# A change to a kernel

A Trainium2 kernel in raw Bass. Each change is traced through the code before it is run; then its result is given, and at the end why.

## The inputs

The reference program's inputs, by name, type and shape:

~~~text
L0_attn_x: float32 [1, 4096, 512]
L0_attn_w_qkv: float32 [1536, 512]
L0_attn_w_out: float32 [512, 512]
L0_attn_w_c1: float32 [128, 512]
L0_attn_w_c2: float32 [1, 128]
L0_ffn_w_gate: int8 [512, 2048]
L0_ffn_w_up: int8 [512, 2048]
L0_ffn_w_down: int8 [2048, 512]
L0_ffn_s_gate: float32 [2048]
L0_ffn_s_up: float32 [2048]
L0_ffn_s_down: float32 [512]
~~~

## The kernel

This version passes the check below. Parts that the changes do not touch are left out, as marked.

~~~python
from contextlib import ExitStack
import concourse.bass as bass
from concourse import mybir
F32 = mybir.dt.float32
F16 = mybir.dt.float16
BF16 = mybir.dt.bfloat16
I32 = mybir.dt.int32
ALU = mybir.AluOpType
ACT = mybir.ActivationFunctionType
AX = mybir.AxisListType
P = 128
EMB = 512
HEADS = 16
HEAD_DIM = EMB // HEADS
HALF = HEAD_DIM // 2
WINDOW = 64
# ... lines 17 to 19 left out
KC = EMB // P
TILE = 512
NB = TILE // P
HG = 4
NG = HEADS // HG
STEPS = NB * NG
X1_SCALE = 2.0 ** 10
PROB_BITS = 14
MASKED = -(2.0 ** 120)
EXPONENT_BITS = 0x7F800000
assert STEPS == INTER // P and WINDOW * 2 == P
def done(kind, instruction, steps=1):
    instruction.then_inc(kind[0], steps)
def wait(kind, eng, tile, n):
    sem, per_tile = kind
    value = tile * per_tile + (n + 1)
    if isinstance(value, int) and value <= 0:
        return
    eng.wait_ge(sem, value)
def free_view(ap, dims, offset=0):
    return bass.AP(ap.tensor, ap.offset + offset, [list(ap.ap[0])] + [list(d) for d in dims])
def build(nc, x, xT, w_qkvT, w_outT, w_gate, w_up, w_down, s_gate, s_up, s_down, rope, mask_mid, mask_first, unit,
# ... lines 42 to 47 left out
    with ctx:
        def sb(name, shape, dt):
            return ctx.enter_context(nc.sbuf_tensor(name, shape, dt))
        def sem(name):
            return ctx.enter_context(nc.semaphore(name))
# ... lines 53 to 78 left out
        qkT = sb("qkT", [P, 2 * NB + 1, HEADS, P], F16)
        v_own = sb("v_own", [P, NB, HEADS, 2, HEAD_DIM], F16)
        v_cross = sb("v_cross", [P, NB + 1, HEADS, 2, HEAD_DIM], F16)
        probs = sb("probs", [P, 2, HG, P], F32)
        row_sum = sb("row_sum", [P, 2, HG], F32)
# ... lines 84 to 86 left out
        inv_sum = sb("inv_sum", [P, 2, HG], F32)
# ... lines 88 to 97 left out
        x_rows = qkT[:, 0:2, :, :].rearrange("p s h c -> p (s h c)").bitcast(F32).rearrange("p (b n) -> p b n", b=NB)
# ... lines 99 to 101 left out
        split_flat = [fuse[:, :, :, :].rearrange("p s a t -> p (s a t)")[:, at * 2 * TILE:at * 2 * TILE + 2 * HEADS * P]
                      for at in SPLIT_AT]
        qk_split = [flat.rearrange("p (z h r d) -> p z h r d", z=2, h=HEADS, r=4) for flat in split_flat]
        x1_split = qkT[:, 2:4, :, :].rearrange("p s h c -> p (s h c)").rearrange("p (b z n) -> p b z n", b=NB, z=2)
        o_rows = v_own[:, :, :, :, :].rearrange("p b h z d -> p (b h z d)").bitcast(F32)\
            .rearrange("p (b n) -> p b n", b=NB)
        def halves(rows):
            return rows.bitcast(F16).rearrange("p (z h c) -> p z h c", z=2, h=HG)
        xT_slots = [halves(xT_sb[:, i, :, :].rearrange("p k t -> p (k t)")) for i in range(NB)]
        y_slots = [halves(y[:, i, :]) for i in range(2)]
        wu_slots = [wu[:, i, 0:2 * HG * P].rearrange("p (z h c) -> p z h c", z=2, h=HG) for i in range(2)]
# ... lines 113 to 120 left out
        S_BANKS, O_BANK = (4, 6, 5), 7
# ... lines 122 to 126 left out
        DOWN_BANKS = (5, 7)
        def ev(name, per_tile):
            return sem(name), per_tile
        v_done = ev("v_done", NB)
        qk_done = ev("qk_done", NB)
        scores_done = ev("scores_done", STEPS)
        pv_done = ev("pv_done", STEPS)
        gate_done = ev("gate_done", STEPS)
        up_done = ev("up_done", STEPS)
        down_done = ev("down_done", NB)
        proj_done = ev("proj_done", NB)
        v_high = ev("v_high", NB)
        qk_high = ev("qk_high", 4 * NB)
        fuse_high = ev("fuse_high", STEPS)
        exp_done = ev("exp_done", STEPS)
        probs_high = ev("probs_high", STEPS)
        tanh_done = ev("tanh_done", STEPS)
        x1_high = ev("x1_high", NB)
        k_carried = ev("k_carried", 1)
        tables_scaled = ev("tables_scaled", 1)
        rope_read = ev("rope_read", NB)
        rope_done = ev("rope_done", NB)
        qk_low = ev("qk_low", NB)
        max_done = ev("max_done", STEPS)
        bias_done = ev("bias_done", STEPS)
        gated = ev("gated", STEPS)
        fused = ev("fused", STEPS)
        fuse_low = ev("fuse_low", STEPS)
        sum_inverted = ev("sum_inverted", STEPS)
        probs_ready = ev("probs_ready", STEPS)
        probs_low = ev("probs_low", STEPS)
        v_low = ev("v_low", NB)
        o_kept = ev("o_kept", STEPS // 2)
        down_read = ev("down_read", NB)
        ln2_chain = ev("ln2_chain", 4 * NB)
        y_ready = ev("y_ready", NB)
        proj_read = ev("proj_read", NB)
        ln1_chain = ev("ln1_chain", 3 * NB)
        x1_ready = ev("x1_ready", NB)
        x1_low = ev("x1_low", NB)
        x1_moved = ev("x1_moved", NB)
        rstd2 = ev("rstd2", NB)
        rstd1 = ev("rstd1", NB)
        xmax_found = ev("xmax_found", 1)
        xmax_spread = ev("xmax_spread", 1)
        scale_chain = ev("scale_chain", 8)
# ... lines 173 to 179 stand in the diff
        passed = sem("passed")
        tables_in = sem("tables_in")
        rows_in = sem("rows_in")
        first_rows_in = sem("first_rows_in")
        y_moved = [sem(f"y_moved{i}") for i in range(2)]
        wout_in, wffn_in, const_in, sdown_in = sem("wout_in"), sem("wffn_in"), sem("const_in"), sem("sdown_in")
        wq_even_in = [sem(f"wq_even_in{k}") for k in range(KC)]
        wq_odd_in, wv_in = sem("wq_odd_in"), sem("wv_in")
        setup = sem("setup")
        SETUP_MAXIMA = KC + 1 + NB + 2
        pool_setup = sem("pool_setup")
        v_setup = sem("v_setup")
        v_spread = sem("v_spread")
        V_SETUP_STEPS = 9
        next_xT_in = sem("next_xT_in")
        consts_ready = sem("consts_ready")
        sdown_scaled = sem("sdown_scaled")
        fuse_inverted = sem("fuse_inverted")
        raw_const = y[:, :, :].rearrange("p a n -> p (a n)")
# ... lines 199 to 206 stand in the diff
            wait(x1T_in[half], eng, f, 31)
        def wait_xT(eng, a, j):
            wait(xT_in[j], eng, a, 15)
        def qk_banks(j, ffn):
            even, odd = (2 * (j % 2), 2 * (j % 2) + 1) if ffn else FIRST_QK_BANKS[j]
            return bank32[even], bank32[odd]
        def v_bank(j, ffn):
            return bank32[(V_BANKS if ffn else FIRST_V_BANKS)[j]]
        def proj_bank(j, ffn):
            return bank32[j if ffn else FIRST_PROJ_BANKS[j]]
        def s_bank(s, ffn):
            return bank32[S_BANKS[s % 3] if ffn or s >= 3 else FIRST_S_BANKS[s]]
        def split_place(s, ffn):
            return xT_slots[s % 2] if ffn else (y_slots + wu_slots)[s % 4]
        def probsT_place(s, ffn):
            return (xT_slots[2:] + y_slots)[s % 4] if ffn else x1_slots[s % NB]
        def wait_probsT(eng, a, s, ffn):
            if ffn:
                wait(probsT_in[s % 4], eng, a - 1, 16 * (s // 4 + 1) - 1)
            else:
                eng.wait_ge(first_probsT_in[s % NB], 16 * (s // NB + 1))
        def wait_v_cross(eng, a, j):
            wait(v_cross_in[j], eng, a, 31)
# ... lines 230 to 235 left out
        def low_operands(j, i, ffn):
            z, odd = i // 2, i % 2
            part = slice(odd * HALF, (odd + 1) * HALF)
            twice = slice(2, 4) if z == 0 else slice(1, 4, 2)
            exact = free_view(rope_place(j, ffn)[2 * odd], [[HALF, HEADS], [0, 2], [1, HALF]], z * EMB // 2)
            high = free_view(qk_split[j % 2][:, z, 0, 0, part], [[P, HEADS], [0, 2], [1, HALF]])
            return qk_split[j % 2][:, z, :, twice, part], exact, high
        def probs_place(s, ffn):
            if ffn or s % 4 < 2:
                return probs[:, s % 2, :, :]
            return ffn_tmp[:, s % 2, :].rearrange("p (h c) -> p h c", h=HG)
        def bodies(eng, first, body):
            first()
            with eng.Fori(1, NT - 1) as t:
# ... lines 250 to 254 left out
        def _(sp):
            def load_xT(a, j, ffn=True):
                wait(*((pv_done, sp, a - 1, STEPS - 1) if ffn else (v_done, sp, a - 1, j)))
                src = xT.rearrange("(k p) s -> p k s", p=P)[:, :, bass.ds(a * TILE + j * P, P)]
                sp.dma_start(xT_sb[:, j, :, :], src).then_inc(xT_in[j][0], 16)
            def load_tables(a):
                wait(rope_read, sp, a - 1, NB - 1)
                src = rope[bass.ds(a * TILE, TILE), :].rearrange("(b p) c -> p b c", p=P)
                sp.dma_start(tables[:, :, :, :].rearrange("p b c i -> p b (c i)"), src).then_inc(tables_in, 16)
            def turn_qk(a, j):
                if j == 2 and not (isinstance(a, int) and a == 0):
                    for half in range(2):
                        wait_x1T(sp, a - 1, half)
                        sp.sem_inc(passed, 1)
                if j < 2:
                    wait(x1_moved, sp, a - 1, 2 * j + 1)
                    sp.sem_inc(passed, 1)
                wait(qk_low, sp, a, j)
                sp.sem_inc(passed, 1)
# ... lines 274 to 287 stand in the diff
                    sp.dma_start(v_cross[part, b, :, :, :].rearrange("p h z d -> p (h z d)"),
                                 v_own[part, j, :, :, :].rearrange("p h z d -> p (h z d)")).then_inc(v_cross_in[j][0], 16)
            def load_rows(a, j):
                if j == 0:
                    wait(scores_done, sp, a, 2 * NG - 1)
                sp.dma_start(x_rows[:, j, :], x[bass.ds(a * TILE + j * P, P), :]).then_inc(rows_in, 16)
            def turn_probs(a, s, ffn):
                wait(pv_done, sp, a, s - 4)
                sp.sem_inc(passed, 1)
                if ffn and s in (2, 3):
                    sp.wait_ge(y_moved[s - 2], ((a - 1) * (NB // 2) + 1) * 16)
                    sp.sem_inc(passed, 1)
                wait(probs_low, sp, a, s)
                sp.sem_inc(passed, 1)
                sp.dma_start_transpose(probsT_place(s, ffn).rearrange("p z h c -> p (z h) c"),
                                       split_place(s, ffn).rearrange("p z h c -> p (z h c)"))\
                    .then_inc(probsT_in[s % 4][0] if ffn else first_probsT_in[s % NB], 16)
            def turn_x1(f, j):
                wait(x1_low, sp, f, j)
                sp.sem_inc(passed, 1)
                sp.dma_start_transpose(x1T[:, :, :, j * P:(j + 1) * P].rearrange("p z k t -> p (z k) t"),
                                       x1_split[:, j, :, :].rearrange("p z n -> p (z n)")).then_inc(x1T_in[j // 2][0], 16)
            w_src = w_qkvT.rearrange("(k p) n -> p k n", p=P)
            load_xT(0, 0)
            for k in range(KC):
                sp.dma_start(wqkv[:, k, 0:EMB], w_src[:, k, 0:EMB]).then_inc(wq_even_in[k], 16)
            load_xT(0, 1)
            sp.dma_start(wqkv[:, :, EMB:2 * EMB], w_src[:, :, EMB:2 * EMB]).then_inc(wq_odd_in, 16)
            for src, dst in ((s_gate, s_raw[:, 0:STEPS]), (s_up, s_raw[:, STEPS:2 * STEPS])):
                sp.dma_start(dst, src).then_inc(const_in, 16)
            for j in range(2, NB):
                load_xT(0, j)
            load_tables(0)
            sp.dma_start(wqkv[:, :, 2 * EMB:], w_src[:, :, 2 * EMB:]).then_inc(wv_in, 16)
            sp.dma_start(next_xT.rearrange("p (k s) -> p k s", k=KC),
                         xT.rearrange("(k p) s -> p k s", p=P)[:, :, TILE:2 * TILE]).then_inc(next_xT_in, 16)
            sp.dma_start(sdown[:, :], s_down.to_broadcast([P, EMB])).then_inc(sdown_in, 16)
            sp.dma_start(wout[:, :, :], w_outT.rearrange("(k p) n -> p k n", p=P)).then_inc(wout_in, 16)
# ... lines 326 to 355 stand in the diff
                        turn_probs(a, s, ffn)
                        if s < 2:
                            cross_v(a, NB - 2 + s)
                        if 0 <= s - (2 * NG - 2) < NB:
                            load_rows(a, s - (2 * NG - 2))
                    if more:
                        for j in range(NB):
                            load_xT(a + 1, j)
                        load_tables(a + 1)
            bodies(sp, first, body)
        @block.gpsimd
        def _(pool):
            pool.memset(half_power[:, :], -0.5).then_inc(pool_setup, 1)
            pool.wait_ge(setup, SETUP_MAXIMA)
            pool.partition_all_reduce(power[:, 0:2], largest[:, 0:2], P, bass.bass_isa.ReduceOp.absmax)\
                .then_inc(pool_setup, 1)
            pool.wait_ge(v_setup, 3)
            pool.partition_all_reduce(power[:, 2:5], largest[:, 2:5], P, bass.bass_isa.ReduceOp.absmax)\
                .then_inc(v_spread, 1)
            def split_probs(a, s, ffn):
                wait(probs_high, pool, a, s)
                place = split_place(s, ffn)
                done(probs_low, pool.tensor_tensor(place[:, 1, :, :], probs_place(s, ffn), place[:, 0, :, :],
                                                   ALU.subtract))
            def split_fuse(f, s):
                wait(fuse_high, pool, f, s)
                done(fuse_low, pool.tensor_tensor(fuse[:, s, 1, :], ffn_tmp[:, s % 2, :], fuse[:, s, 0, :],
                                                  ALU.subtract))
            def spread_maximum(a):
                wait(xmax_found, pool, a - 1, 0)
                pool.sem_inc(passed, 1)
                done(xmax_spread, pool.partition_all_reduce(power[:, 0:1], largest[:, 0:1], P,
                                                            bass.bass_isa.ReduceOp.absmax))
            def keep_x1(a, j, ffn):
# ... lines 390 to 400 stand in the diff
                pool.tensor_tensor(place[0], place[0], place[1], ALU.subtract)
                done(rope_done, pool.tensor_tensor(place[2], place[2], place[3], ALU.add))
            def invert_deviation1(a, j):
                i = j % 2
                wait(ln1_chain, pool, a, 3 * j + 2)
                done(rstd1, pool.tensor_tensor(rstd[:, i:i + 1], mean_var[:, i, 1:2], half_power[:, :], ALU.pow))
# ... lines 407 to 429 stand in the diff
                wait(x1_moved, pool, a, NB - 1)
                pool.sem_inc(passed, 1)
                wait(qk_low, pool, a, NB - 1)
                pool.dma_start(wd[:, :, :], w_down.rearrange("(s p) n -> p s n", p=P)).then_inc(wffn_in, 16)
# ... lines 434 to 440 stand in the diff
                        split_probs(a, s - 1, ffn)
                    if s:
                        split_fuse(f, s - 1)
                if attn:
                    split_probs(a, STEPS - 1, ffn)
                split_fuse(f, STEPS - 1)
                if attn:
                    for j in range(NB):
                        invert_deviation1(a, j)
                    if more:
                        spread_maximum(a)
                for j in range(NB):
                    i = 2 + j % 2
                    wait(ln2_chain, pool, f, 4 * j + 3)
# ... lines 455 to 460 stand in the diff
            def product(dst, pairs):
                for i, (lhsT, rhs) in enumerate(pairs):
                    last = pe.matmul(dst, lhsT, rhs, start=(i == 0), stop=(i == len(pairs) - 1))
                return last
            def qkv(j, part, dst, parts=range(KC)):
                cols = slice(part * EMB, (part + 1) * EMB)
                for k in parts:
                    last = pe.matmul(dst, xT_sb[:, j, k, :], wqkv[:, k, cols], start=(k == 0), stop=(k == KC - 1))
                return last
            def project_even(a, j, ffn, early=False, parts=range(KC)):
                wait_xT(pe, a, j)
                if parts[0]:
                    pass
                elif early:
                    wait(*((v_low, pe, a - 1, 2) if j == 0 else (proj_read, pe, a - 1, 0)))
                elif ffn:
# ... lines 477 to 479 left out
                even, _ = qk_banks(j, ffn)
                for k in parts:
# ... lines 482 to 484 left out
            def project_odd(a, j, ffn, early=False, parts=range(KC)):
                if parts[0] == 0 and early:
                    wait(*((v_low, pe, a - 1, 2) if j == 0 else (proj_read, pe, a - 1, 1)))
                if j == 0 and not ffn:
                    pe.wait_ge(wq_odd_in, 16)
                last = qkv(j, 1, qk_banks(j, ffn)[1], parts)
                if parts[-1] == KC - 1:
                    done(qk_done, last)
            def project_v(a, j, ffn, parts=range(KC)):
                if parts[0]:
# ... lines 495 to 506 left out
                last = qkv(j, 2, v_bank(j, ffn), parts)
                if parts[-1] == KC - 1:
                    done(v_done, last)
            def scores(a, s, ffn):
                b, g = s // NG, s % NG
                dst = s_bank(s, ffn)
                if not ffn:
                    if s == 0:
                        pe.wait_ge(consts_ready, 1)
                    elif s < 3:
                        wait(rope_read, pe, a, 1)
                    elif s in (4, 5):
                        wait(rope_read, pe, a, 2)
                    elif s >= 3:
                        wait(probs_ready, pe, a, s - 3)
                    mask = mask_start if s < NG else mask_tile
                    for quarter in range(4):
# ... lines 524 to 530 stand in the diff
                    wait(k_carried, pe, a, 0)
                if ffn and s >= 3:
                    wait(probs_ready, pe, a, s - 3)
                elif ffn:
                    wait(v_low, pe, a, s)
                for h in range(HG):
                    head = HG * g + h
                    k_block = qkT[:, 2 * NB - 1 - b, head, :]
                    k_first = free_view(k_block, [[HEADS * P + WINDOW, 2], [1, WINDOW]])
                    for quarter, keys in enumerate((k_first, k_first, k_block, k_block)):
                        rows = slice(quarter * P // 4, (quarter + 1) * P // 4)
                        last = pe.matmul(dst[rows, h * P:(h + 1) * P], qkT[:, b, head, rows], keys,
                                         start=ffn, stop=ffn or h == HG - 1)
                done(scores_done, last)
            def weigh_v(a, s, ffn):
                b, g = s // NG, s % NG
# ... lines 547 to 550 left out
                if s == 0:
                    wait(v_low, pe, a, NB - 1 if ffn else 0)
# ... lines 553 to 555 left out
                for half, v in ((0, v_cross), (1, v_own)):
                    for z in range(2):
                        for h in range(HG):
                            weights = free_view(probsT_place(s, ffn)[:, 0, h, half * WINDOW:(half + 1) * WINDOW],
                                                [[HG * P, 2], [1, WINDOW]])
                            last = pe.matmul(dst[h * HEAD_DIM:(h + 1) * HEAD_DIM, half * P:(half + 1) * P],
                                             v[:, b, HG * g + h, z, :], weights, start=(z == 0), stop=(z == 1))
                done(pv_done, last)
            def inner(w, s, dst, rows=slice(0, TILE)):
                cols = slice(s * P, (s + 1) * P)
                return product(dst[:, rows], [(w[:, k, cols], x1T[:, z, k, rows]) for k in range(KC) for z in range(2)])
            def project_o(a, j, ffn):
# ... lines 568 to 572 left out
                else:
                    wait(*((rope_read, pe, a, NB - 1), (v_low, pe, a, NB - 1), (probs_ready, pe, a, STEPS - 3),
                           (probs_ready, pe, a, STEPS - 2))[j])
                done(proj_done, product(proj_bank(j, ffn), [(o_rows[:, j, k * P:(k + 1) * P], wout[:, k, :]) for k in range(KC)]))
            def down(f, j, attn):
                if j >= 2:
                    wait(down_read, pe, f, j - 2)
                elif attn:
# ... lines 581 to 583 left out
                rows = slice(j * P, (j + 1) * P)
                for s in range(STEPS):
                    if j == 0 and (s == 0 or s >= STEPS - 2):
                        wait(fuse_low, pe, f, STEPS - 3 if s == 0 else s)
                    for z in range(2):
                        last = pe.matmul(bank32[DOWN_BANKS[j % 2]], fuse[:, s, z, rows], wd[:, s, :],
                                         start=(s == 0 and z == 0), stop=(s == STEPS - 1 and z == 1))
                done(down_done, last)
            def warm_up():
                wait(k_carried, pe, 0, 0)
                zeros = qkT[:, 2 * NB, 0:HG, WINDOW:P]
                for _ in range(8):
                    pe.matmul(bank32[7][0:WINDOW, 0:HG * WINDOW].rearrange("p (h c) -> p h c", h=HG),
                              qkT[:, 2 * NB, 0, WINDOW:P], zeros, start=True, stop=True)
# ... lines 598 to 638 left out
            def body(t, attn, ffn, more):
                a, f = t, t - 1
                if attn:
# ... lines 642 to 648 left out
                for s in range(STEPS):
                    gate_bank, up_bank = bank32[2 * (s % 2)], bank32[2 * (s % 2) + 1]
                    rows = slice(0, TILE)
                    if s == 0 and not attn:
                        wait(proj_read, pe, f, 1)
                        wait_x1T(pe, f, 0)
                        rows = slice(TILE // 2, TILE)
                        inner(wg, s, gate_bank, slice(0, TILE // 2))
                    if s == 0:
                        pe.wait_ge(wffn_in, 3 * 16)
                        for half in range(2):
                            wait_x1T(pe, f, half)
                    if s >= 2:
                        wait(gated, pe, f, s - 2)
                    elif attn:
# ... lines 664 to 670 left out
                    if attn:
# ... lines 672 to 680 left out
                if attn:
# ... lines 682 to 687 left out
                for j in range(NB):
                    down(f, j, attn)
                if more:
# ... lines 691 to 696 left out
        def _(act):
# ... lines 698 to 708 left out
            def split_high(a, j, ffn):
                wait(rope_done, act, a, j)
                if j >= 2:
                    wait_qkT(act, a, j - 2)
                for i in range(4):
                    z, odd = i // 2, i % 2
                    src = free_view(rope_place(j, ffn)[2 * odd], [[HALF, HEADS], [0, 2], [1, HALF]], z * EMB // 2)
                    twice = slice(0, 2) if z == 0 else slice(0, 4, 2)
                    done(qk_high, copy(qk_split[j % 2][:, z, :, twice, odd * HALF:(odd + 1) * HALF], src))
            def keep_v(a, j, ffn):
                if ffn:
                    wait(proj_done, act, a - 1, j)
                if j == 0 and ffn:
                    wait(scale_chain, act, a - 1, 7)
                    wait_v_cross(act, a - 1, NB - 1)
                    copy(v_cross[WINDOW:P, 0, :, :, :].rearrange("p h z d -> p (h z d)"),
                         v_cross[WINDOW:P, NB, :, :, :].rearrange("p h z d -> p (h z d)"), carry_scale[WINDOW:P, :])
# ... lines 726 to 728 left out
                done(v_high, copy(v_own[:, j, :, 0, :], v_bank(j, ffn).rearrange("p (h d) -> p h d", h=HEADS),
# ... lines 730 to 732 left out
            def exponentials(a, s, ffn):
                wait(bias_done, act, a, s)
                wait(sum_inverted, act, a, s - 2)
                for h in range(HG):
                    unit = s_bank(s, ffn)[:, h * P:(h + 1) * P]
                    last = act.activation(unit, unit, ACT.Exp,
                                          bias=neg_max[:, s % 2, h // 3, h % 3:h % 3 + 1], scale=qk_scale[:, 2:3],
                                          accum_out=row_sum[:, s % 2, h:h + 1])
                done(exp_done, last)
            def keep_probs_high(a, s, ffn):
                if s == 0 and ffn:
                    wait(v_done, act, a, NB - 1)
                buffers = 2 if ffn else 4
                if s >= buffers:
                    wait_probsT(act, a, s - buffers, ffn)
                wait(probs_ready, act, a, s)
                done(probs_high, copy(split_place(s, ffn)[:, 0, :, :], probs_place(s, ffn)))
            def split_x1_high(a, j, ffn):
                wait(x1_ready, act, a, j)
                done(x1_high, copy(x1_split[:, j, 0, :], rows_place(ffn)[:, j, :], X1_SCALE))
            def first():
                a, ffn = 0, False
                act.wait_ge(wv_in, 16)
                squares(largest[:, 3:4], wqkv[:, :, 2 * EMB:], x1[:, :, :])
                act.wait_ge(next_xT_in, 16)
                squares(largest[:, 4:5], next_xT, wg[:, 0:2, :].rearrange("p k n -> p (k n)").bitcast(F32))
# ... lines 759 to 774 stand in the diff
                for j in range(NB):
                    split_x1_high(a, j, ffn)
            def body(t, attn, ffn, more):
                a, f = t, t - 1
                if attn:
                    split_high(a, 1, ffn)
                    keep_v(a, 0, ffn)
                    split_high(a, 2, ffn)
                    keep_v(a, 1, ffn)
                    split_high(a, 3, ffn)
                    keep_v(a, 2, ffn)
                    exponentials(a, 0, ffn)
                    keep_v(a, 3, ffn)
                for s in range(STEPS):
                    if attn and s:
                        exponentials(a, s, ffn)
# ... lines 791 to 793 left out
                    if attn and s - 1 in SPLIT_AT:
                        wait_qkT(act, a, 2 + SPLIT_AT.index(s - 1))
                    if attn and s == 0:
                        keep_probs_high(a, s, ffn)
                    if attn and s == 1:
                        wait(qk_low, act, a, NB - 1)
                    if s:
                        keep_fuse_high(f, s - 1)
                if attn:
                    keep_probs_high(a, STEPS - 1, ffn)
                keep_fuse_high(f, STEPS - 1)
                if attn:
# ... lines 806 to 811 left out
                if more:
                    split_high(a + 1, 0, ffn)
            act.dma_start(raw_const[:, 0:P], mask_first).then_inc(y_moved[0], 16)
            act.dma_start(raw_const[:, P:2 * P], mask_mid).then_inc(y_moved[1], 16)
            act.dma_start(raw_const[:, 2 * P:3 * P], unit).then_inc(const_in, 16)
            act.wait_ge(consts_ready, 1)
            copy(warm[:, :], tanh_scale[:, 0:1])
            bodies(act, first, body)
            for i in range(2):
                act.wait_ge(y_moved[i], 16 * (1 + NT * NB // 2))
        @block.vector
        def _(dve):
            def rope_products(a, j, ffn, parts=range(4)):
                even, odd = qk_banks(j, ffn)
                heads = [[HALF, 2 * HEADS], [1, HALF]]
                def table(i):
                    return free_view(tables[:, j, i, :], [[0, 2 * HEADS], [1, HALF]])
                if parts[0] == 0:
                    wait(qk_done, dve, a, j)
                if j >= 2:
                    wait(qk_high, dve, a, 4 * (j - 2) + 3)
                    wait(qk_low, dve, a, j - 2)
                place = rope_place(j, ffn)
                for part in parts:
                    i = (0, 3, 1, 2)[part]
                    src = (even, odd, odd, even)[i]
                    last = dve.tensor_tensor(free_view(place[i], heads), free_view(src, heads), table(i), ALU.mult)
                if parts[-1] == 3:
                    done(rope_read, last)
            def rope_sums(a, j, ffn):
                place = rope_place(j, ffn)
                wait(rope_read, dve, a, j)
                dve.tensor_tensor(place[0], place[0], place[1], ALU.subtract)
                done(rope_done, dve.tensor_tensor(place[2], place[2], place[3], ALU.add))
            def split_low(a, j, ffn):
                for i in range(4):
                    wait(qk_high, dve, a, 4 * j + i)
                    last = dve.tensor_tensor(*low_operands(j, i, ffn), ALU.subtract)
                done(qk_low, last)
            def split_v(a, j, ffn):
                wait(v_high, dve, a, j)
                done(v_low, dve.scalar_tensor_tensor(out=v_own[:, j, :, 1, :],
# ... lines 854 to 859 stand in the diff
                wait(sum_inverted, dve, a, s)
                inverse = free_view(inv_sum[:, s % 2, :], [[1, HG], [0, P]])
                wait(probs_low, dve, a, s - 2 if ffn else s - 4)
                units = s_bank(s, ffn).rearrange("p (h c) -> p h c", h=HG)
                done(probs_ready, dve.scalar_tensor_tensor(out=probs_place(s, ffn), in0=units, scalar=2.0 ** PROB_BITS,
                                                            in1=inverse, op0=ALU.mult, op1=ALU.mult))
            def keep_o(a, pair):
                wait(pv_done, dve, a, 2 * pair + 1)
                b, g = pair // 2, 2 * (pair % 2)
                parts = bank32[O_BANK].rearrange("p (q z c) -> p q c z", q=4, z=2)
                done(o_kept, dve.tensor_reduce(o_rows[:, b, g * P:(g + 2) * P].rearrange("p (q c) -> p q c", q=4),
                                               parts, AX.X, ALU.add))
            def maxima(a, s, ffn):
                wait(scores_done, dve, a, s)
                if not ffn:
                    done(max_done, dve.tensor_reduce(row_max[:, s % 2, 0:2, 0:2],
# ... lines 876 to 879 left out
                for h in range(HG):
                    unit = s_bank(s, ffn)[:, h * P:(h + 1) * P]
                    last = dve.tensor_tensor_reduce(out=unit, in0=unit, in1=mask_tile[:, :], scale=1.0, scalar=MASKED,
                                                    op0=ALU.add, op1=ALU.max, accum_out=row_max[:, s % 2, h // 2, h % 2:h % 2 + 1])
                done(max_done, last)
# ... lines 885 to 920 left out
            def finish_x1(a, j, ffn):
                wait(rstd1, dve, a, j)
                rows = rows_place(ffn)[:, j, :]
                done(x1_ready, dve.tensor_scalar(rows, rows, mean_var[:, j % 2, 0:1],
                                                  rstd[:, j % 2:j % 2 + 1], ALU.subtract, ALU.mult))
            def split_x1(a, j, ffn):
                wait(x1_high, dve, a, j)
                done(x1_low, dve.scalar_tensor_tensor(out=x1_split[:, j, 1, :], in0=rows_place(ffn)[:, j, :], scalar=X1_SCALE,
                                                       in1=x1_split[:, j, 0, :], op0=ALU.mult, op1=ALU.subtract))
# ... lines 930 to 940 left out
            def finish_y(f, j):
                rows_y, i = y[:, j % 2, :], 2 + j % 2
                wait(rstd2, dve, f, j)
                done(y_ready, dve.tensor_scalar(rows_y, rows_y, mean_var[:, i, 0:1], rstd[:, i:i + 1],
                                                 ALU.subtract, ALU.mult))
# ... lines 946 to 976 left out
            def attention_step(a, s, ffn):
                if ffn and s >= 4 and s % 2 == 0:
                    keep_o(a, s // 2 - 2)
# ... lines 980 to 984 left out
                    bias(a, s + 1)
                if not early and (s or not ffn):
                    weights(a, s, ffn)
            before = qkT[:, 2 * NB, :, WINDOW:P]
            def carry_keys(a):
                wait(scale_chain, dve, a - 1, 7)
                wait_qkT(dve, a - 1, NB - 1)
                done(k_carried, dve.tensor_scalar(before, qkT[:, NB, :, WINDOW:P], carry_scale[:, :], None, ALU.mult))
            def first_rope(a):
                start_tables(a)
                rope_products(a, 0, True)
                rope_sums(a, 0, True)
            def first():
                a, ffn = 0, False
                start_tables(a)
                rope_products(a, 0, ffn)
                rope_sums(a, 0, ffn)
                rope_products(a, 1, ffn, range(2))
# ... lines 1003 to 1037 stand in the diff
                dve.wait_ge(v_setup, V_SETUP_STEPS + 1)
                take_x1(a, 2, ffn)
                start_x1(a, 2, ffn)
                keep_o(a, STEPS // 2 - 1)
                split_x1(a, 0, ffn)
                split_x1(a, 1, ffn)
                finish_x1(a, 2, ffn)
                take_x1(a, 3, ffn)
                start_x1(a, 3, ffn)
                split_x1(a, 2, ffn)
                finish_x1(a, 3, ffn)
                split_x1(a, 3, ffn)
                dve.tensor_scalar(power[:, 2:3].bitcast(I32), power[:, 2:3].bitcast(I32), EXPONENT_BITS, None, ALU.bitwise_and)\
                    .then_inc(fuse_inverted, 1)
                dve.wait_ge(fuse_inverted, 1)
                dve.reciprocal(fuse_inv[:, :], power[:, 2:3]).then_inc(fuse_inverted, 1)
# ... lines 1054 to 1059 left out
            def body(t, attn, ffn, more):
                a, f = t, t - 1
                if attn:
                    for j in range(NB):
                        if j:
                            rope_products(a, j, ffn)
# ... lines 1066 to 1073 left out
                for s in range(STEPS):
                    if s:
                        swiglu(f, s - 1)
                    if attn:
                        attention_step(a, s, ffn)
                swiglu(f, STEPS - 1)
                if attn:
                    keep_o(a, STEPS // 2 - 2)
                    for j in range(NB + 2):
# ... lines 1083 to 1085 left out
                        if j == 1:
                            keep_o(a, STEPS // 2 - 1)
# ... lines 1088 to 1091 left out
                    if more:
                        tile_maximum(a)
                start_y(f, 0)
                if more:
# ... lines 1096 to 1100 left out
                if more:
# ... lines 1102 to 1128 left out
            dve.memset(v_cross[WINDOW:P, 0, :, :, :].rearrange("p h z d -> p (h z d)"), 0.0)
# ... lines 1130 to 1173 left out
def kernel(L0_attn_x, L0_attn_w_qkv, L0_attn_w_out, L0_attn_w_c1, L0_attn_w_c2, L0_ffn_w_gate, L0_ffn_w_up,
# ... lines 1175 to 1190 left out
    row, key = np.arange(WINDOW)[:, None], np.arange(WINDOW)[None, :]
    own = np.where(key <= row, 0.0, MASKED)
    earlier = np.where(key > row, 0.0, MASKED)
    nothing = np.full((WINDOW, WINDOW), MASKED)
# ... lines 1195 to 1219 left out
~~~

## The check

Each version is built for the chip and then run in the instruction-level simulator with its race detector on. The run must end, and the outputs must be finite and agree with the reference within bounds. A version can fail by a data race, a semaphore race, a deadlock, NaN or inf, wrong values, a read of memory that it has not written, or a refusal by the build. The simulator fills memory that was never written with NaN and refuses most reads of bytes that still belong to an earlier tile.

## Change 1, to the kernel above

~~~diff
--- before.py
+++ after.py
@@ -173,7 +173,7 @@
         qkT_in = [ev(f"qkT_in{j}", 32) for j in range(NB)]
         probsT_in = [ev(f"probsT_in{i}", 16 * STEPS // 4) for i in range(4)]
         first_probsT_in = [sem(f"first_probsT_in{i}") for i in range(NB)]
-        first_qkT_in = [[sem(f"first_qkT_in{j}_{g}") for g in range(NG)] for j in range(NB)]
+        first_qkT_in = [[sem(f"first_qkT_in{j}_{g}") for g in range(2)] for j in range(NB)]
         v_cross_in = [ev(f"v_cross_in{j}", 32) for j in range(NB)]
         x1T_in = [ev(f"x1T_in{i}", 32) for i in range(2)]
         xT_in = [ev(f"xT_in{j}", 16) for j in range(NB)]
@@ -199,8 +199,8 @@
         s_raw = ffn_tmp[:, 0, 0:2 * STEPS]
         def wait_qkT(eng, a, j):
             if isinstance(a, int) and a == 0:
-                for g in range(NG):
-                    eng.wait_ge(first_qkT_in[j][g], 32)
+                for half in range(2):
+                    eng.wait_ge(first_qkT_in[j][half], 32)
             else:
                 wait(qkT_in[j], eng, a - 1, 31)
         def wait_x1T(eng, f, half):
@@ -274,14 +274,15 @@
                 for z, slot in ((0, j), (1, 2 * NB - 1 - j)):
                     sp.dma_start_transpose(qkT[:, slot, :, :], split_flat[j % 2][:, z * HEADS * P:(z + 1) * HEADS * P])\
                         .then_inc(qkT_in[j][0], 16)
-            def first_turn_qk(j, g):
-                if g == 0:
+            def first_turn_qk(j, half):
+                if half == 0:
                     wait(qk_low, sp, 0, j)
                     sp.sem_inc(passed, 1)
+                heads = slice(half * HEADS // 2, (half + 1) * HEADS // 2)
                 for z, slot in ((0, j), (1, 2 * NB - 1 - j)):
-                    at = (z * HEADS + g * HG) * P
-                    sp.dma_start_transpose(qkT[:, slot, g * HG:(g + 1) * HG, :], split_flat[j % 2][:, at:at + HG * P])\
-                        .then_inc(first_qkT_in[j][g], 16)
+                    at = (z * HEADS + heads.start) * P
+                    sp.dma_start_transpose(qkT[:, slot, heads, :], split_flat[j % 2][:, at:at + HEADS * P // 2])\
+                        .then_inc(first_qkT_in[j][half], 16)
             def cross_v(a, j):
                 wait(v_low, sp, a, j)
                 for part, b in ((slice(0, WINDOW), j), (slice(WINDOW, P), j + 1)):
@@ -326,30 +327,32 @@
             sp.dma_start(first_x_rows, x[0:TILE, :].rearrange("(b p) n -> p b n", p=P)).then_inc(first_rows_in, 16)
             def first():
                 a = 0
-                for j in range(2):
-                    for g in range(NG):
-                        first_turn_qk(j, g)
-                cross_v(a, 0)
+                first_turn_qk(0, 0)
+                first_turn_qk(0, 1)
+                first_turn_qk(1, 0)
                 for s in range(STEPS):
                     turn_probs(a, s, False)
-                    if s in (1, 2, 7, 8):
-                        j, g = {1: (2, 0), 2: (2, 2), 7: (3, 0), 8: (3, 2)}[s]
-                        first_turn_qk(j, g)
-                        first_turn_qk(j, g + 1)
-                    if s in (4, 6, 8):
-                        cross_v(a, s // 2 - 1)
-                    if s in (6, 9):
+                    if s == 0:
+                        first_turn_qk(1, 1)
+                    if s in (2, 3):
+                        first_turn_qk(2, s - 2)
+                    if s in (4, 7):
                         for j in range(2):
-                            load_xT(a + 1, 2 * (s // 9) + j, False)
-                    if s == 7:
+                            load_xT(a + 1, 2 * (s // 7) + j, False)
+                    if s in (5, 6):
+                        first_turn_qk(3, s - 5)
+                    if s == 8:
                         load_tables(a + 1)
             def body(t, attn, ffn, more):
                 a, f = t, t - 1
+                if attn:
+                    turn_qk(a, 0)
                 for j in range(NB):
                     turn_x1(f, j)
                 if attn:
                     for j in range(NB):
-                        turn_qk(a, j)
+                        if j:
+                            turn_qk(a, j)
                         if 1 <= j < NB - 1:
                             cross_v(a, j - 1)
                     for s in range(STEPS):
@@ -390,11 +393,12 @@
                 wait(x1_ready, pool, a, j)
                 pool.sem_inc(passed, 1)
                 done(x1_moved, pool.tensor_copy(x1[:, j, :], rows_place(ffn)[:, j, :]))
-            def split_low(a, j, ffn):
-                for i in range(4):
+            def split_low(a, j, ffn, parts=range(4)):
+                for i in parts:
                     wait(qk_high, pool, a, 4 * j + i)
                     last = pool.tensor_tensor(*low_operands(j, i, ffn), ALU.subtract)
-                done(qk_low, last)
+                if parts[-1] == 3:
+                    done(qk_low, last)
             def rope_sums(a, j, ffn):
                 place = rope_place(j, ffn)
                 wait(rope_read, pool, a, j)
@@ -407,23 +411,25 @@
             def first():
                 a, ffn = 0, False
                 rope_sums(a, 2, ffn)
+                split_low(a, 2, ffn)
                 for s in range(STEPS):
                     split_probs(a, s, ffn)
-                    if s == 0:
-                        split_low(a, 2, ffn)
-                    if s == 3:
+                    if s == 2:
                         rope_sums(a, 3, ffn)
-                    if s == 4:
-                        split_low(a, 3, ffn)
+                    if s in (3, 4):
+                        split_low(a, 3, ffn, range(2 * (s - 3), 2 * (s - 2)))
                 for j in range(2):
                     invert_deviation1(a, j)
                 for i in range(NB):
                     pool.wait_ge(first_probsT_in[i], 16 * STEPS // NB)
                 for src, dst in ((w_gate, wg), (w_up, wu)):
                     pool.dma_start(dst[:, :, :], src.rearrange("(k p) n -> p k n", p=P)).then_inc(wffn_in, 16)
+                split_low(a + 1, 0, True)
+                for j in range(2):
+                    keep_x1(a, j, ffn)
                 for j in range(2, NB):
                     invert_deviation1(a, j)
-                for j in range(NB):
+                for j in range(2, NB):
                     keep_x1(a, j, ffn)
                 wait(x1_low, pool, a, NB - 1)
                 pool.sem_inc(passed, 1)
@@ -434,7 +440,7 @@
             def body(t, attn, ffn, more):
                 a, f = t, t - 1
                 if attn:
-                    for j in range(NB):
+                    for j in range(1, NB):
                         split_low(a, j, ffn)
                 for s in range(STEPS):
                     if attn and s:
@@ -455,6 +461,8 @@
                     done(rstd2, pool.tensor_tensor(rstd[:, i:i + 1], mean_var[:, i, 1:2], half_power[:, :], ALU.pow))
                     if attn:
                         keep_x1(a, j, ffn)
+                if more:
+                    split_low(a + 1, 0, ffn)
             bodies(pool, first, body)
         @block.tensor
         def _(pe):
@@ -524,7 +532,7 @@
                         rows = slice(quarter * P // 4, (quarter + 1) * P // 4)
                         pe.matmul(dst[rows, :].rearrange("p (h c) -> p h c", h=HG), unit_rows[:, rows],
                                   free_view(mask[:, :], [[0, HG], [1, P]]), start=True, stop=False)
-                    pe.wait_ge(first_qkT_in[b][g], 32)
+                    pe.wait_ge(first_qkT_in[b][g // 2], 32)
                 elif g == 0:
                     wait_qkT(pe, a, b)
                 if s == 0:
@@ -759,16 +767,16 @@
                 split_high(a, 0, ffn)
                 split_high(a, 1, ffn)
                 exponentials(a, 0, ffn)
+                split_high(a, 2, ffn)
                 exponentials(a, 1, ffn)
                 keep_v(a, 0, ffn)
                 keep_probs_high(a, 0, ffn)
-                split_high(a, 2, ffn)
                 for s in range(2, STEPS):
                     exponentials(a, s, ffn)
                     keep_probs_high(a, s - 1, ffn)
                     if s in (5, 7, 9):
                         keep_v(a, s // 2 - 1, ffn)
-                    if s == 6:
+                    if s == 5:
                         split_high(a, 3, ffn)
                 keep_probs_high(a, STEPS - 1, ffn)
                 split_high(a + 1, 0, True)
@@ -854,6 +862,11 @@
                                                       in0=v_bank(j, ffn).rearrange("p (h d) -> p h d", h=HEADS),
                                                       scalar=v_scale[:, 1:2], in1=v_own[:, j, :, 0, :],
                                                       op0=ALU.mult, op1=ALU.subtract))
+            def cross_v(a, j):
+                wait(v_low, dve, a, j)
+                for part, b in ((slice(0, WINDOW), j), (slice(WINDOW, P), j + 1)):
+                    done(v_cross_in[j], dve.tensor_copy(v_cross[part, b, :, :, :].rearrange("p h z d -> p (h z d)"),
+                                                        v_own[part, j, :, :, :].rearrange("p h z d -> p (h z d)")), 16)
             def weights(a, s, ffn):
                 wait(exp_done, dve, a, s)
                 done(sum_inverted, dve.reciprocal(inv_sum[:, s % 2, :], row_sum[:, s % 2, :]))
@@ -1003,35 +1016,37 @@
                 split_low(a, 0, ffn)
                 rope_products(a, 1, ffn, range(2, 4))
                 rope_sums(a, 1, ffn)
+                rope_products(a, 2, ffn)
                 maxima(a, 0, ffn)
                 bias(a, 0)
                 first_v_scale()
                 maxima(a, 1, ffn)
                 bias(a, 1)
-                rope_products(a, 2, ffn)
                 split_low(a, 1, ffn)
                 weights(a, 0, ffn)
                 maxima(a, 2, ffn)
                 bias(a, 2)
                 weights(a, 1, ffn)
                 split_v(a, 0, ffn)
+                cross_v(a, 0)
                 for s in range(2, STEPS):
                     attention_step(a, s, ffn)
                     if s >= 5 and s % 2:
                         keep_o(a, (s - 5) // 2)
                     if s in (5, 7, 9):
                         split_v(a, s // 2 - 1, ffn)
-                    if s == 4:
+                        cross_v(a, s // 2 - 1)
+                    if s == 3:
                         rope_products(a, 3, ffn)
                     if s in (11, 14):
                         take_x1(a, s // 14, ffn)
                 next_scales(a, ffn)
                 for j in range(2):
                     start_x1(a, j, ffn)
-                keep_o(a, STEPS // 2 - 2)
                 carry_keys(a + 1)
                 start_tables(a + 1)
                 rope_products(a + 1, 0, True)
+                keep_o(a, STEPS // 2 - 2)
                 for j in range(2):
                     finish_x1(a, j, ffn)
                 rope_sums(a + 1, 0, True)
~~~

### Trace

1. Hunks in order.
   - `first_qkT_in` shrinks from 4 to 2 semaphores per block, and `wait_qkT` follows.
   - `first_turn_qk` transposes 8 heads at a time.
   - SP `first()` is reordered and loses `cross_v`. SP `body` moves `turn_qk(a, 0)` ahead of `turn_x1`.
   - Pool `split_low` gets `parts`. Pool `first()` is reordered, and `split_low(a + 1, 0)` moves to the end of the previous body.
   - PE waits on `first_qkT_in[b][g // 2]`.
   - ACT moves `split_high` of blocks 2 and 3 earlier.
   - DVE gains `cross_v`. `rope_products` 2 and 3 come earlier, and `keep_o(6)` comes later.

2. Half indices. For half 1, `heads` is 8:16. Query source columns are 1024:2048 and key columns are (16+8)*128 = 3072 to 4096. The destination is `[128, 8, 128]`. Each semaphore receives two increments of 16, so 32. Groups 0 and 1 read heads 0 to 7 (half 0), and groups 2 and 3 read half 1. The new index `[g // 2]` selects exactly those.

3. Does every half get turned? SP issues (0,0), (0,1), (1,0), then (1,1) after probs 0. It issues (2,0) and (2,1) after probs 2 and 3, and (3,0) and (3,1) after probs 5 and 6. All eight appear, half 0 first, so the `qk_low` wait precedes both halves. All transposes remain on SP, so no second transposing stream exists.

4. Split buffers. Block 2 reuses `qk_split[0]`. ACT `split_high(2)` calls `wait_qkT(act, a, 0)`, which needs both halves of block 0, and SP issues those first. Pool's low writes follow `qk_high`, so they follow that wait as well. Block 3 waits on (1,0) and (1,1), the latter after `turn_probs(0)`. ACT has run `keep_probs_high(0)` long before s == 5, so no cycle forms.

5. Early block 2 on DVE. `rope_products(a, 2)` waits `qk_done(2)`, `qk_high(3)` and `qk_low(0)`. It now precedes `maxima(0)`. Scores 4 and 5 wait `rope_read` 2 and use banks 6 and 5, which suggests those are block 2's banks. Scores 0 waits nothing from block 2. PE's order for the first tile is left out, so this closes only against printed waits.

6. Block 3. DVE does its products after attention step 3. Pool waits for them after `split_probs(2)`, then runs `split_probs(3)`, parts 0:2, `split_probs(4)`, parts 2:4. ACT at s = 5 runs exp 5, high 4, `keep_v(1)`, then `split_high(3)`. Pool parts 0:2 need the ACT writes. ACT needs `rope_done(3)`, which pool gave earlier. DVE meanwhile needs `probs_low(1)` at 5, `probs_low(2)` at 6 and `probs_low(3)` at 7, all before the blocked spot. DVE weights 6 needs exp 6, which follows `split_high(3)`. No loop closes. `range(2, 4)[-1] == 3` posts `qk_low` once.

7. SP loads. At s = 4 SP waits `v_done` 0 and 1 before probs 5. Pv 4 needs v block 1 anyway. At s = 7 it waits `v_done` 3 before turning probs 8. Would PE issue v 3 after pv 8? ACT takes v 3 at step 9, and DVE there keeps only pv 5. The exact PE position is left out, but a place behind pv 8 looks unlikely.

8. DVE `cross_v`. Reads of `v_own` need the high half (waited in `split_v`) and the low half. The Trainium skill (VectorE: DVE Perf Modes) says a same-engine read after write needs a semaphore, and `wait(v_low, dve, a, j)` is that wait. Partitions 0:64 and 64:128 start alike on both sides, and dtypes match. Blocks 0, 1, 2, 3 are crossed after steps 1, 5, 7, 9. Pv 4, 8 and 12 need blocks 1, 2, 3. The `keep_o` at 5, 7 and 9 needs pv 1, 3 and 5, so no deadlock follows.

9. Its semaphore. Two increments of 16 make 32 in tile 0, and DMAs add 32 in tile 1. SP's tile 1 copies wait `v_low(1, j)`, posted by DVE after its tile 0 copies in a FIFO. So the wait for 32 can be met only by DVE increments. The skill's DMA page advises a dedicated semaphore that is 0 at first DMA use. Here it stands at 32 with no DMA in flight. An engine increment of 16 is a builder question; `done` already has a `steps` argument.

10. SP body: `turn_qk(a, 0)` writes qkT slots 0 and 7 before `turn_x1` has waited `x1_low`. Slot 0 is 4096 bytes, rows 0 and 1 of `x_rows`, which ACT `split_x1_high` and DVE `split_x1` read. `x1_moved` covers Pool's read. Does `qk_low(a, 0)` cover the others? Pool posts it after ACT's `split_high(a, 0)`, which is last in ACT's previous body, after its x1 splits. ACT waited `rope_done(a, 0)`; the DVE part appears to follow its x1 loop at `if more:`. In tile 0 the rope precedes `split_x1`, but `first_x_rows` is loaded before any qkT transpose and must outlive them all, so it cannot lie in slots 0 to 7. Slot 7 is last read at scores step 7. The order holds.

11. Pool's tail in `first()`. `split_low(1, 0)` waits ACT's `split_high(a + 1, 0, True)`, which needs DVE `rope_sums(1, 0)`, after finishes 0 and 1. Those need rstd 0 and 1, already given. Deviations 2 and 3 come afterwards and DVE asks for them later. `keep_x1` 0 and 1 overwrite x1 slots last read by pv 12 and 13. DVE's `keep_o(6)` waits pv 13 before `finish_x1`, so that is ordered. Rows 2 and 3 come after `keep_o(7)`, which waits pv 15.

12. `keep_o(6)` after `rope_products(1, 0)`. Pv 14 reuses O_BANK and so should need `o_kept(6)`. DVE now needs `qk_done(1, 0)` first. If PE issued that projection after pv 14, it would hang. The `early` branch waits only `v_low(a - 1, 2)`, and `parts` lets it be spread over earlier steps, which suggests it is issued ahead of pv 14. Those PE lines are left out. The location of `rope_place(0, True)` is hidden too, so its overlap with late probs cannot be tested.

13. Counts: body pool handles j = 1 to 3, and block 0 comes from the previous tile under `more`, so `qk_low` still gets four per tile, in order.

14. Weighing. No printed line yields a fault. The riskiest new access is the slot 0 transpose ahead of `turn_x1`, closed by `wait(qk_low, sp, a, j)` through ACT's `split_high`. The remaining doubt is a hang at step 12 or 7, then a hidden overlap. The forecast is that it passes.

Verdict before the run: it passes the check (chance of passing: 69 in 100).

### Result

The version failed with a semaphore race.

~~~text
SemaphoreRace: SP (I-76) waits for semaphore $119 qk_low >= 2, which can be met by DVE (I-5624) (incremented it to 2) and also by Pool (I-617) (incremented it to 3): on hardware the wait may pass after either.
~~~

## Trying a fix

SP's wait for `qk_low >= 2` is `wait(qk_low, sp, 0, j)` in `first_turn_qk(1, 0)`. In tile 0 DVE posts counts 1 and 2 from its `split_low` of blocks 0 and 1, and Pool posts 3 for block 2. Change 1 moved Pool's `split_low(a, 2, ffn)` ahead of `split_probs(a, 0, ffn)`. Before, `probs_high` 0 led back through `probs_ready` 0 to DVE's `weights(a, 0, ffn)`, which follows DVE's block 1 post. Now Pool needs only ACT's `split_high(a, 2, ffn)`, which needs `rope_done` 2 and block 0's transposes, so either post may come second. A repair can order Pool's post after DVE's second. A wait in Pool's `first()` supplies that and keeps the early position. Block 3 and tile 1 follow on Pool itself; no second such place is printed.

~~~diff
--- before.py
+++ after.py
@@ -412,4 +412,6 @@
                 a, ffn = 0, False
                 rope_sums(a, 2, ffn)
+                wait(qk_low, pool, a, 1)
+                pool.sem_inc(passed, 1)
                 split_low(a, 2, ffn)
                 for s in range(STEPS):
~~~

Pool's third `qk_low` now comes after DVE's two, so only DVE can bring the count to 2. The wait closes no printed cycle: Pool gives `rope_done` 2 first, and DVE's block 1 split needs ACT's `split_high(a, 1, ffn)` and steps 0 and 1, none of which needs Pool's block 2. The extra `passed` increment is awaited nowhere printed. The remaining risk is a second fault in left-out PE lines or in the moved transposes; a pass is more likely than not. Chance of passing: 76 in 100.

The patched version passed the check.

The run confirms that the added wait removes the race and that no other fault shows; the patched version was not run on a chip. The patch cures the fault. It holds all four of Pool's block 2 subtractions, though the post alone needs the order, so their overlap with DVE's block 1 split is lost. The `sem_inc` was not tested alone.

## Why change 1 failed

The rule that decides the case concerns a wait for at least a count. An increment that the wait did not count is safe when it is ordered after the wait, or after the increments that the wait counted. Pool's block 2 post had neither order.

Before the change two paths protected it: Pool's own `split_probs(a, 0, ffn)`, and ACT's `keep_probs_high(a, 0, ffn)`, which stood ahead of `split_high(a, 2, ffn)`.

A chip could be harmed (not run): the architecture page makes engines independent except through semaphores, so SP could transpose block 1 before its low halves are written.

The trace in hindsight. Step 13 went wrong: "`qk_low` still gets four per tile, in order". It counted increments and asserted the order without asking which engine makes each in tile 0. Step 14's "No printed line yields a fault" was false as well. Step 3's "the `qk_low` wait precedes both halves" holds, but the wait tests only a count, so it does not show that the block is ready.

Step 9 did examine who can meet a wait, but only for `v_cross_in`. Step 4 touched ACT's and Pool's block 2 work, but only for buffer reuse and cycles. Step 5 followed DVE's early block 2 products and step 6 block 3, and no step asked whether Pool's block 2 could now post before DVE's block 1.

The printed code was enough. DVE's `first()` has `rope_products(a, 2, ffn)` before `split_low(a, 1, ffn)`, and Pool's has `split_low(a, 2, ffn)` before the loop. Nothing there or in ACT's `first()` makes Pool wait for DVE's block 1.

The hangs feared in steps 7 and 12 concern lines that the patched version keeps, and it ran to its end in the simulator.

To carry over. When a change reorders work around a counting semaphore that more than one engine increments, list each increment with its engine. For each wait, check that every increment it does not count is still ordered after the wait or after the increments it counted. A correct total does not show which increment meets a wait.
